# A change to a kernel

A Trainium2 kernel in raw Bass. Each change is traced through the code before it is run; then its result is given, and at the end why.

## The inputs

From the reference program:

~~~python
kernel_name = 'mk_hybrid_d2_jaxref_r8_84f127'
~~~

The reference program's inputs, by name, type and shape:

~~~text
L0_attn_a_x: float32 [2, 1024, 128]
L0_attn_a_x_r: float32 [128]
L0_attn_a_x_w: float32 [128]
L0_attn_a_x_k: float32 [128]
L0_attn_a_x_v: float32 [128]
L0_attn_a_x_a: float32 [128]
L0_attn_a_x_b: float32 [128]
L0_attn_a_x_g: float32 [128]
L0_attn_a_W_r: float32 [128, 128]
L0_attn_a_W_w: float32 [128, 128]
L0_attn_a_W_k: float32 [128, 128]
L0_attn_a_W_v: float32 [128, 128]
L0_attn_a_W_a: float32 [128, 128]
L0_attn_a_W_b: float32 [128, 128]
L0_attn_a_W_g: float32 [128, 128]
L0_attn_a_W_o: float32 [128, 128]
L0_attn_a_b_o: float32 [128]
L0_attn_a_gn_w: float32 [128]
L0_attn_a_gn_b: float32 [128]
L0_attn_b_gamma1: float32 [128]
L0_attn_b_beta1: float32 [128]
L0_attn_b_wq: float32 [128, 16, 8]
L0_attn_b_wk: float32 [128, 16, 8]
L0_attn_b_wv: float32 [128, 16, 8]
L0_attn_b_wo: float32 [16, 8, 128]
L0_attn_b_w1: float32 [128, 512]
L0_attn_b_b1: float32 [512]
L0_attn_b_w2: float32 [512, 128]
L0_attn_b_b2: float32 [128]
L0_ffn_W_router: float32 [128, 4]
L0_ffn_W1: float32 [4, 128, 512]
L0_ffn_b1: float32 [4, 512]
L0_ffn_Wo: float32 [512, 128]
L0_ffn_bo: float32 [128]
L0_ffn_ln_gamma: float32 [128]
L0_ffn_ln_beta: float32 [128]
L1_attn_a_Wq: bfloat16 [1024, 128]
L1_attn_a_bq: bfloat16 [1024]
L1_attn_a_Wk: bfloat16 [1024, 128]
L1_attn_a_bk: bfloat16 [1024]
L1_attn_a_Wv: bfloat16 [1024, 128]
L1_attn_a_bv: bfloat16 [1024]
L1_attn_a_Wo: bfloat16 [128, 1024]
L1_attn_a_bo: bfloat16 [128]
L1_attn_b_in_proj_w: float32 [128, 544]
L1_attn_b_conv_k: float32 [4, 1, 544]
L1_attn_b_conv_b: float32 [544]
L1_attn_b_theta: float32 [1, 1, 32, 8, 1]
L1_attn_b_decay_slopes: float32 [28]
L1_attn_b_anchor_slopes: float32 [4]
L1_attn_b_score_scale: float32 [32]
L1_attn_b_deriv_logits: float32 [3]
L1_attn_b_W_re: float32 [8, 8]
L1_attn_b_W_im: float32 [8, 8]
L1_attn_b_norm_scale: float32 [16]
L1_attn_b_out_proj_w: float32 [256, 128]
L1_ffn_Wq: float32 [128, 2560]
L1_ffn_Wkv: float32 [128, 5120]
L1_ffn_Ws: float32 [128, 40]
L1_ffn_Wd: float32 [128, 40]
L1_ffn_Wo: float32 [64, 640]
~~~

## The kernel

This version passes the check below. Parts that the changes do not touch are left out, as marked.

~~~python
from contextlib import ExitStack, contextmanager
import concourse.bass as bass
import numpy as np
from concourse import mybir
F32 = mybir.dt.float32
BF16 = mybir.dt.bfloat16
ALU = mybir.AluOpType
ACT = mybir.ActivationFunctionType
AX = mybir.AxisListType
P = 128
BATCH = 2
SEQ = 1024
TOKENS = BATCH * SEQ
TILES = TOKENS // P
CHUNK = 512
# ... lines 16 to 30 left out
        before = self.n
# ... lines 32 to 37 left out
class Core:
    def __init__(self, nc, dram, ctx):
# ... lines 40 to 46 left out
        self.banks = ctx.enter_context(nc.psum_tensor("banks", [P, 8, CHUNK], F32))
        self.ps = [self.banks[:, i, :] for i in range(8)]
# ... lines 49 to 55 left out
    def clear(self):
        numbers = sorted(handle.num for handle in self.in_use)
        for first, last in self.runs(numbers):
            self.nc.gpsimd.sem_clear(range(first, last + 1))
# ... lines 60 to 68 left out
def dve_norm(core, step, src, dst, square, stat, eps, var_ready, rstd_ready, turn):
# ... lines 70 to 72 left out
    step(v.tensor_tensor(dst[:], src[:], core.col(stat[:, 0]), ALU.subtract))
# ... lines 74 to 77 left out
    step.eng.wait_ge(rstd_ready, turn)
    return v.tensor_tensor(dst[:], dst[:], core.col(stat[:, 3]), ALU.mult)
def act_rstd(core, act, stat, var_ready, rstd_ready, turn):
    act.wait_ge(var_ready, turn)
# ... lines 82 to 93 left out
def act_tile_rstd(core, act, stat, tiles, var_ready, rstd_ready, turn):
    span = slice(tiles[0], tiles[-1] + 1)
    act.wait_ge(var_ready, turn)
# ... lines 97 to 106 left out
def act_copy_transposed(core, act, dst, full, empty, turn=0):
    for g in range(CHUNKS):
        act.wait_ge(full, turn + g + 1)
# ... lines 110 to 127 left out
def rwkv_stage(core):
    nc, d = core.nc, core.dram
    H, K = 16, 8
    STEPS = 64
# ... lines 132 to 135 left out
    BLOCKS = STEPS // BLOCK
# ... lines 137 to 141 left out
    with ExitStack() as ctx:
# ... lines 143 to 220 left out
        def _(pe):
# ... lines 222 to 229 left out
            def project(i):
                for c in range(CHUNKS):
                    pe.wait_ge(mixed_ready, 4 * i + c + 1)
                    n = use_of(i, c)
                    wait_ring(pe, n)
                    mm(core.ps[n % RING], weights[:, PLACE[ORDER[i]], :], mixed[i % 2][:, chunk_of(c)], start=True,
                       stop=True).then_inc(proj_full, 1)
# ... lines 237 to 260 left out
            for i in range(3):
                project(i)
            lengths()
            project(3)
            project(4)
            spread(0)
            project(5)
# ... lines 268 to 272 left out
            project(6)
# ... lines 274 to 298 left out
            def turn(m):
                pe.wait_ge(wide_ready, m + 1)
                if m >= 2:
                    pe.wait_ge(wide_copied, m - 1)
                for t in range(4):
                    ins = nc.tensor.transpose(core.ps[m % 2][:, t * P:(t + 1) * P], wide[:, group(m)][:, t, :], core.ident[:])
                ins.then_inc(wide_full, 1)
# ... lines 306 to 346 left out
            turn(0)
            turn(1)
# ... lines 349 to 351 left out
            for c in range(PER - 1):
# ... lines 353 to 356 left out
                if c in (1, 2):
                    turn(c + 1)
                elif c in (5, 6):
                    turn(c - 1)
                elif c in (9, 10):
                    turn(c - 3)
# ... lines 363 to 375 left out
        def _(act):
# ... lines 377 to 382 left out
            def place(i):
                n = ORDER[i]
                for c in range(CHUNKS):
                    act.wait_ge(proj_full, 4 * i + c + 1)
                    src = core.ps[use_of(i, c) % RING]
                    if n == "g":
                        dst = g_t[:, chunk_of(c)]
                    else:
                        off = 1 if n == "r" else 0
                        dst = seq[n][:, pieces_of(c), off:off + STEPS]
                        if n in "ab":
                            nc.scalar.activation(square[i][:, chunk_of(c)], src, ACT.Square).then_inc(sq_ready, 1)
                        src = by_piece(src)
                    f, scale = func.get(n, (ACT.Copy, 1.0))
                    nc.scalar.activation(dst, src, f, scale=scale).then_inc(proj_ready, 1)
# ... lines 398 to 404 left out
            for i in range(3):
                place(i)
            act.wait_ge(sq_full, 1)
            nc.scalar.activation(inv[:], core.ps[RING], ACT.Sqrt).then_inc(len_ready, 1)
            for i in range(3, 7):
                place(i)
# ... lines 411 to 429 left out
            def copy_turned(m):
                b, first = m % 2, m // 2 * 4
                dst = core.xt[:, first * P:(first + 4) * P] if b else core.xn[:, first:first + 4, :].rearrange("p t c -> p (t c)")
# ... lines 433 to 493 left out
        def _(dve):
# ... lines 495 to 498 left out
            def normalise(c):
                dve.wait_ge(rstd_ready, c + 1)
                for t in tiles_of(c):
                    ins = v.tensor_scalar(core.xn[:, t, :], core.x[:, t, :], moments[:, t, 0:1], stat[:, 1, t:t + 1], ALU.subtract, ALU.mult)
                ins.then_inc(normed, 1)
            def shift(c):
                dve.wait_ge(xt_copied, c + 1)
                at = c * CHUNK
                first = at + (c % 2 == 0)
                if c % 2 == 0:
                    step.later(v.tensor_scalar(diff[:, at:at + 1], core.xt[:, at:at + 1], -1.0, None, ALU.mult))
                step(v.tensor_tensor(diff[:, first:at + CHUNK], core.xt[:, first - 1:at + CHUNK - 1], core.xt[:, first:at + CHUNK], ALU.subtract))
# ... lines 511 to 588 left out
            last = state[:, 1]
            def widen(m):
                v.tensor_tensor(wide[:, group(m)].rearrange("p n (h k) -> p n h k", k=K), last[:, group(m), K:ROWS].unsqueeze(2).to_broadcast([P, 4, H, K]),
                                head[:].unsqueeze(1).unsqueeze(3).to_broadcast([P, 4, H, K]), ALU.mult).then_inc(wide_ready, 1)
            border = borders[:].rearrange("p (b c) k -> p b c k", b=BATCH)
            own = last.rearrange("p (b c) r -> p b c r", b=BATCH)
# ... lines 595 to 649 left out
def routed_ffn_stage(core, tag):
    nc, d = core.nc, core.dram
    E, I = 4, 512
# ... lines 653 to 656 left out
    with ExitStack() as ctx:
# ... lines 658 to 698 left out
        def _(pe):
# ... lines 700 to 745 left out
            def project(c):
                pe.wait_ge(hidden_ready, 4 * c + 4)
                if c:
                    pe.wait_ge(y_added, c)
                else:
                    pe.wait_ge(rows_in, 4 * 16)
                for t in range(4):
                    for j in range(IB):
                        ins = mm(y_ps[:, t * P:(t + 1) * P], hidden[:, c % 2, j, t * P:(t + 1) * P], wo[:, j, :],
                                 start=(j == 0), stop=(j == IB - 1))
                ins.then_inc(y_full, 1)
# ... lines 757 to 760 left out
            for c in range(CHUNKS):
# ... lines 762 to 765 left out
                else:
                    project(c - 1)
# ... lines 768 to 774 left out
                if more:
                    masks(c + 1, (0, 1))
                    if c:
                        project(c - 1)
                    masks(c + 1, (2, 3))
            project(CHUNKS - 1)
# ... lines 781 to 819 left out
        def _(dve):
# ... lines 821 to 824 left out
            def normalise(c):
                dve.wait_ge(rstd_ready, c + 1)
                for t in tiles_of(c):
                    ins = v.tensor_scalar(core.xn[:, t, :], core.x[:, t, :], moments[:, t, 0:1], stat[:, 1, t:t + 1], ALU.subtract, ALU.mult)
                ins.then_inc(normed, 1)
            def split_bias():
                dve.wait_ge(b1_in, PARTS * 16)
                step(v.tensor_copy(b1_parts[:], b1[:]))
                step(v.tensor_tensor(b1_rest[:], b1[:], b1_parts[:], ALU.subtract))
                step.later(v.tensor_copy(b1_parts[GAP:2 * GAP], b1_rest[GAP:2 * GAP]))
                step(v.tensor_copy(b1_parts[2 * GAP:ROWS], b1_rest[2 * GAP:ROWS]))
                step(v.tensor_tensor(b1_rest[2 * GAP:ROWS], b1_rest[2 * GAP:ROWS], b1_parts[2 * GAP:ROWS], ALU.subtract))
                v.tensor_copy(b1_parts[2 * GAP:ROWS], b1_rest[2 * GAP:ROWS]).then_inc(b1_ready, 1)
            def route(c):
                dve.wait_ge(logits_full, c + 1)
                scores = logits[:, 0:4 * E].rearrange("p (t e) -> p t e", e=E)
                own = hot[:, 4 * c:4 * c + 4]
                step(v.tensor_reduce(best[:], scores, AX.X, ALU.max))
                step(v.tensor_tensor(own[:, :, 0:E], scores, core.col(best[:], E), ALU.is_equal))
                step(v.tensor_scalar(left[:], own[:, :, 0], -1.0, 1.0, ALU.mult, ALU.add))
                for e in range(1, E):
                    step(v.tensor_tensor(own[:, :, e], own[:, :, e], left[:], ALU.mult))
                    if e + 1 < E:
                        step(v.tensor_tensor(left[:], left[:], own[:, :, e], ALU.subtract))
                for part in range(1, PARTS):
                    ins = v.tensor_copy(own[:, :, part * GAP:part * GAP + E], own[:, :, 0:E])
                ins.then_inc(hot_ready, 1)
# ... lines 852 to 861 left out
            def finish(c):
# ... lines 863 to 866 left out
                for t in tiles_of(c):
                    step.later(v.scalar_tensor_tensor(out=y[:, t, :], in0=y[:, t, :], scalar=moments2[:, t, 0:1], in1=gamma[:],
                                                      op0=ALU.subtract, op1=ALU.mult))
# ... lines 870 to 878 left out
            route(0)
# ... lines 880 to 883 left out
            for c in range(CHUNKS):
# ... lines 885 to 889 left out
                if c + 1 < CHUNKS:
                    route(c + 1)
# ... lines 892 to 896 left out
def linear_attention_stage(core):
# ... lines 898 to 904 left out
    with ExitStack() as ctx:
# ... lines 906 to 957 left out
        def _(pe):
# ... lines 959 to 966 left out
            def project(c):
                if c:
                    pe.wait_ge(q_ready, c)
                    pe.wait_ge(k_ready, c)
                    pe.wait_ge(v_ready, c)
                else:
                    pe.wait_ge(qkv_in, 3 * 16)
                pe.wait_ge(ln_copied, c + 1)
                mm(q_ps, wq[:], core.xt[:, chunk_of(c)], start=True, stop=True).then_inc(q_full, 1)
                for t in range(4):
                    at = (4 * c + t) * P
                    ins = mm(k_ps[:, t * P:(t + 1) * P], core.xt[:, at:at + P], wkv[:, 0:P], start=True, stop=True)
                    last = mm(v_ps[:, t * P:(t + 1) * P], core.xt[:, at:at + P], wkv[:, P:2 * P], start=True, stop=True)
                ins.then_inc(k_full, 1)
                last.then_inc(v_full, 1)
# ... lines 982 to 1055 left out
            project(0)
            turn_ln(1)
            project(1)
# ... lines 1059 to 1061 left out
            project(2)
# ... lines 1063 to 1065 left out
            project(3)
# ... lines 1067 to 1165 left out
        def _(dve):
            v = nc.vector
            step = Chain(dve, dve_step)
            def normalise(i, c, dst, src, ready):
                dve.wait_ge(rstd_ready[i], c + 1)
                for t in tiles_of(c):
                    step.later(v.tensor_scalar(dst[:, t, :], src[:, t, :], moments[i][:, t, 0:1], stat[i][:, 1, t:t + 1], ALU.subtract, ALU.mult))
# ... lines 1173 to 1253 left out
class HeadStream:
    T = SEQ // P
# ... lines 1256 to 1260 left out
    def __init__(self, core, ctx, tag, sums):
        nc = self.nc = core.nc
        self.core = core
# ... lines 1264 to 1281 left out
        self.exp_done = sem("exp_done")
# ... lines 1283 to 1298 left out
    def scores(self, pe, j):
        b, t = j // self.T % 2, j % self.T
        if j:
            pe.wait_ge(self.exp_done, 2 * j)
# ... lines 1303 to 1309 left out
    def transpose(self, pe, j):
        pe.wait_ge(self.exp_done, 2 * j + 1)
# ... lines 1312 to 1318 left out
    def subtract(self, pe, j):
        if j == 0:
            pe.wait_ge(self.minus_ready, 1)
        pe.wait_ge(self.r_copied, j + 1)
        self.nc.tensor.matmul(self.home, self.minus[:], self.r_hi[:, j % 2], start=False, stop=True, skip_group_check=True).then_inc(self.r_full, 1)
# ... lines 1324 to 1347 left out
    def act_exp(self, act, j, h):
        act.wait_ge(self.max_ready, 2 * j + h + 1)
        if j >= 2:
            act.wait_ge(self.lo_ready, 2 * (j - 2) + h + 1)
            if h == 0:
                act.wait_ge(self.r_turned, j - 1)
        self.nc.scalar.activation(self.p[:, j % 2, h, :], self.core.banks[:, 2 * h:2 * h + 2, :], ACT.Exp,
                                  bias=self.negmax[:, h:h + 1]).then_inc(self.exp_done, 1)
    def act_hi(self, act, j, h):
        act.wait_ge(self.exp_done, 2 * j + h + 1)
# ... lines 1358 to 1360 left out
    def act_copy(self, act, j):
        act.wait_ge(self.r_turned, j + 1)
        if j >= 2:
            act.wait_ge(self.av_done, 2 * (j - 2) + 1)
        self.nc.scalar.copy(self.r_hi[:, j % 2], self.home).then_inc(self.r_copied, 1)
# ... lines 1366 to 1368 left out
    def pool_lo(self, pool, j, h):
# ... lines 1370 to 1372 left out
        self.nc.gpsimd.tensor_tensor(self.part(self.p_lo, j, h), self.p[:, j % 2, h, 0:self.WIDTH[h]], self.part(self.p_hi, j, h),
                                     ALU.subtract).then_inc(self.lo_ready, 1)
    def turn(self, sp, j, part):
        src, dst, ready = ((self.p_hi, self.t_hi, self.hi_ready), (self.p_lo, self.t_lo, self.lo_ready))[part]
        sp.wait_ge(ready, 2 * j + 2)
        if j >= 2:
            sp.wait_ge(self.av_done, 2 * (j - 2) + 2)
        sp.dma_start(dst[:, j % 2], src[:, j % 2], transpose=True).then_inc(self.turned[j % 2], 16)
    def dve_max(self, dve, j, h):
        dve.wait_ge(self.s_full, 2 * j + h + 1)
        self.nc.vector.tensor_reduce(self.negmax[:, h:h + 1], self.core.banks[:, 2 * h:2 * h + 2, :], AX.XY, ALU.max,
# ... lines 1384 to 1405 left out
    def dve_split_values(self, dve, unit, i):
        dve.wait_ge(self.v_split_hi, 2 * unit + i + 1)
        self.nc.vector.tensor_tensor(self.v_lo[:, unit % 2, self.half(i)], self.v[:, self.half(i)], self.v_hi[:, unit % 2, self.half(i)],
                                     ALU.subtract).then_inc(self.v_split, 1)
class TransferStream:
    T = SEQ // P
# ... lines 1412 to 1415 left out
    def __init__(self, core, ctx, tag, sums):
        nc = self.nc = core.nc
        self.core = core
# ... lines 1419 to 1436 left out
        self.exp_done = sem("exp_done")
# ... lines 1438 to 1452 left out
    def scores(self, pe, j):
        b, t = j // self.T % 2, j % self.T
        if j:
            pe.wait_ge(self.exp_done, 2 * j - 1)
# ... lines 1457 to 1465 left out
    def spent(self, j):
        first = self.pair(j, 1)
        return self.core.banks[:, first:first + 2, :].rearrange("p k n -> p (k n)")[:, 0:2 * self.BY_PE * P]
    def transpose(self, pe, j):
        pe.wait_ge(self.exp_done, 2 * j + 2)
# ... lines 1471 to 1496 left out
    def act_exp(self, act, j, h):
        act.wait_ge(self.max_ready, 2 * j + h + 1)
        if j >= 2:
            act.wait_ge(self.lo_ready, 2 * (j - 2) + h + 1)
            act.wait_ge(self.u_full, j - 1)
        first = self.pair(j, h)
        self.nc.scalar.activation(self.p[:, j % 2, h, :], self.core.banks[:, first:first + 2, :], ACT.Exp,
                                  bias=self.negmax[:, j % 2, h:h + 1]).then_inc(self.exp_done, 1)
    def act_hi(self, act, j, h):
        act.wait_ge(self.exp_done, 2 * j + h + 1)
# ... lines 1507 to 1509 left out
    def act_copy(self, act, j):
        act.wait_ge(self.u_full, j + 1)
        if j >= self.RING:
            act.wait_ge(self.av_done, j - self.RING + 1)
        self.nc.scalar.copy(self.u[:, j % self.RING].rearrange("p g n -> p (g n)"), self.spent(j)).then_inc(self.u_copied, 1)
    def pool_lo(self, pool, j, h):
# ... lines 1516 to 1518 left out
        self.nc.gpsimd.tensor_tensor(self.p_lo[:, j % self.RING, h, :], self.p[:, j % 2, h, 0:self.BY_DMA * P], self.p_hi[:, j % self.RING, h, :],
                                     ALU.subtract).then_inc(self.lo_ready, 1)
    def pool_split(self, pool, j):
# ... lines 1522 to 1524 left out
        self.nc.gpsimd.tensor_tensor(self.u_lo[:, j % self.RING], self.u[:, j % self.RING], self.u_hi[:, j % self.RING],
                                     ALU.subtract).then_inc(self.u_split, 1)
    def turn(self, sp, j, part):
        src, dst, ready = ((self.p_hi, self.t_hi, self.hi_ready), (self.p_lo, self.t_lo, self.lo_ready))[part]
        sp.wait_ge(ready, 2 * j + 2)
        if j >= self.RING:
            sp.wait_ge(self.av_done, j - self.RING + 1)
        sp.dma_start(dst[:, j % self.RING], src[:, j % self.RING].rearrange("p h n -> p (h n)"), transpose=True).then_inc(self.turned[j % self.RING], 16)
    def dve_max(self, dve, j, h):
        dve.wait_ge(self.s_full, 2 * j + h + 1)
        if j >= 2:
            dve.wait_ge(self.exp_done, 2 * (j - 2) + h + 1)
        first = self.pair(j, h)
        self.nc.vector.tensor_reduce(self.negmax[:, j % 2, h:h + 1], self.core.banks[:, first:first + 2, :], AX.XY, ALU.max,
# ... lines 1539 to 1553 left out
    def pool_split_values(self, pool, unit):
        pool.wait_ge(self.v_split_hi, unit + 1)
        self.nc.gpsimd.tensor_tensor(self.v_lo[:, unit % 2], self.v[:], self.v_hi[:, unit % 2], ALU.subtract).then_inc(self.v_split, 1)
def attention_stage(core):
    nc, d = core.nc, core.dram
    PAIRS = 8
    UNITS = PAIRS * BATCH
    tag = "at_"
    with ExitStack() as ctx:
# ... lines 1563 to 1576 left out
        hs = TransferStream(core, ctx, tag, sums=6)
        STEPS = UNITS * hs.T
# ... lines 1579 to 1589 left out
        spare = core.ps[7]
# ... lines 1591 to 1594 left out
        def _(sp):
# ... lines 1596 to 1610 left out
            for j in range(STEPS):
                unit, t = (j - 1) // hs.T, (j - 1) % hs.T
                hs.turn(sp, j, 0)
                if j and t in (1, 3) and unit + 1 < UNITS:
                    exchange(unit + 1, t // 2)
                hs.turn(sp, j, 1)
        @block.tensor
        def _(pe):
# ... lines 1619 to 1623 left out
            def project(unit, n, out):
                pair, b = unit // BATCH, unit % BATCH
                if n < 4:
                    at = b * SEQ + n % 2 * CHUNK
                    for i in range(3):
                        ins = nc.tensor.matmul(out, w[:, n // 2, pair * P:(pair + 1) * P], xt_parts[:, i, at:at + CHUNK],
                                               start=(i == 0), stop=(i == 2))
                    ins.then_inc(proj_full, 1)
                else:
                    for t in range(4):
                        at = b * SEQ + (4 * (n - 4) + t) * P
                        for i in range(3):
                            ins = nc.tensor.matmul(out[:, t * P:(t + 1) * P], xt_parts[:, i, at:at + P],
                                                   w[:, 2, pair * P:(pair + 1) * P], start=(i == 0), stop=(i == 2))
                    ins.then_inc(v_full, 1)
            def project_beside(unit, n):
# ... lines 1640 to 1654 left out
                project(unit, n, spare)
            def output(unit, n):
                pair, b = unit // BATCH, unit % BATCH
                if n == 0:
                    pe.wait_ge(straight_ready, min(unit + 3, UNITS) * 4)
# ... lines 1660 to 1664 left out
                if n >= 1:
                    pe.wait_ge(v_ready, min(2 * unit + 4 + min(n, 2), 2 * UNITS))
# ... lines 1667 to 1670 left out
                for t in range(4):
                    tile = 4 * (n % 2) + t
                    if n < 2:
                        ins = nc.tensor.transpose(spare[:, t * P:(t + 1) * P], hs.o[:, b, tile].rearrange("p h c -> p (h c)"),
                                                  core.ident[:])
                    else:
                        ins = nc.tensor.matmul(spare[:, t * P:(t + 1) * P], o_t[:, tile * P:(tile + 1) * P], wo[:, pair, :],
# ... lines 1678 to 1682 left out
            def for_vector(unit, t):
                if t < 6:
                    if unit + 1 < UNITS:
# ... lines 1686 to 1693 left out
            for n in range(4):
                pe.wait_ge(lo_ready, n % 2 + 1)
                project(0, n, core.ps[n])
            for n in range(4, 6):
                project(0, n, core.ps[n])
# ... lines 1699 to 1717 left out
            for n in range(4):
                output(UNITS - 1, n)
        @block.scalar
        def _(act):
# ... lines 1722 to 1741 left out
            def copy_outputs(unit, n):
                act.wait_ge(ot_full, unit * 2 + n + 1)
                nc.scalar.copy(o_t[:, n * CHUNK:(n + 1) * CHUNK], spare).then_inc(ot_ready, 1)
            hs.act_split_values(act, 0, (v_ready, 2))
            for j in range(STEPS):
# ... lines 1747 to 1749 left out
                if j:
                    hs.act_copy(act, j - 1)
                hs.act_exp(act, j, 0)
                if j and t == 6 and unit + 1 < UNITS:
                    hs.act_split_values(act, unit + 1, (v_ready, (unit + 2) * 2))
                hs.act_hi(act, j, 0)
                hs.act_exp(act, j, 1)
                hs.act_hi(act, j, 1)
            hs.act_copy(act, STEPS - 1)
            for n in range(2):
                copy_outputs(UNITS - 1, n)
        @block.gpsimd
        def _(pool):
# ... lines 1763 to 1777 left out
            for j in range(STEPS):
# ... lines 1779 to 1782 left out
                if unit + 1 < UNITS:
# ... lines 1784 to 1788 left out
        def _(dve):
# ... lines 1790 to 1793 left out
            def normalise(c):
                dve.wait_ge(rstd_ready, c + 1)
                for t in tiles_of(c):
                    ins = v.tensor_scalar(core.xn[:, t, :], core.x[:, t, :], moments[:, t, 0:1], stat[:, 1, t:t + 1], ALU.subtract, ALU.mult)
                ins.then_inc(normed, 1)
            def rest_of(c):
# ... lines 1800 to 1802 left out
                v.tensor_tensor(rest[:, c % 2], core.ps[4 + c], xt_parts[:, 0, chunk_of(c)], ALU.subtract).then_inc(rest_ready, 1)
            def low_part(c):
                dve.wait_ge(mid_ready, c + 1)
                v.tensor_tensor(xt_parts[:, 2, chunk_of(c)], rest[:, c % 2], xt_parts[:, 1, chunk_of(c)], ALU.subtract).then_inc(lo_ready, 1)
# ... lines 1807 to 1824 left out
            def add_outputs(unit, n):
# ... lines 1826 to 1831 left out
                v.tensor_tensor(core.x[:, at:at + 4, :], core.x[:, at:at + 4, :], spare.rearrange("p (t c) -> p t c", c=P),
# ... lines 1833 to 1860 left out
            for j in range(STEPS):
# ... lines 1862 to 1865 left out
                if t < 4 and unit + 1 < UNITS:
                    rotate(unit + 1, t, spare)
                if t in (4, 5) and unit + 1 < UNITS:
                    place_values(unit + 1, t - 4, spare)
# ... lines 1870 to 1875 left out
            for n in range(2):
                add_outputs(UNITS - 1, n)
def expert_attention_stage(core, tag):
    nc, d = core.nc, core.dram
    H, E, D, TOP = 8, 5, 64, 3
    PAIRS = H // 2
    UNITS = PAIRS * BATCH
    ED = E * D
    ROWS_OUT = (P, P, ED - 2 * P)
    T = SEQ // P
    TOTAL = UNITS * T
    LEAD = T + 3
    EARLY = 6 * T + 4 * (LEAD - T)
    with ExitStack() as ctx:
# ... lines 1890 to 1907 left out
        hs = HeadStream(core, ctx, tag, sums=5)
        STEPS = UNITS * T
# ... lines 1910 to 1915 left out
        product_ready = sem("product_ready")
        q_ready, k_ready = sem("q_ready"), sem("k_ready")
        v_ready = sem("v_ready")
        qk_full, qk_ready = sem("qk_full"), sem("qk_ready")
# ... lines 1920 to 1922 left out
        spare, last_bank = core.ps[6:8], lambda k: core.ps[6 + k % 2]
        token_bank, gate_bank = lambda c: core.ps[(0, 1, 6, 7)[c]], lambda c: core.ps[4 + c % 2]
        early_bank = lambda n: core.ps[n % 4 if n < 4 * T else 4 + n % 4]
        def first(j):
            return EARLY + 6 * min(j, TOTAL - LEAD) + 2 * max(0, min(j, TOTAL - T) - (TOTAL - LEAD))
        def kind_of(n):
# ... lines 1929 to 1934 left out
            j = (n - EARLY) // 6 if n < first(TOTAL - LEAD) else TOTAL - LEAD + (n - first(TOTAL - LEAD)) // 2
            i = n - first(j)
            return (j + T, 2, i) if i < 2 else (j + LEAD, (i - 2) // 2, i % 2)
        def last_of(tile, kind):
            if kind == 2:
                return 4 * T + 2 * tile + 1 if tile < T else first(tile - T) + 1
            if tile < T:
                return 4 * tile + 2 * kind + 1
            return 6 * T + 4 * (tile - T) + 2 * kind + 1 if tile < LEAD else first(tile - LEAD) + 2 * kind + 3
# ... lines 1944 to 1957 left out
        def _(sp):
# ... lines 1959 to 1966 left out
            for j in range(STEPS):
                for part in range(2):
                    hs.turn(sp, j, part)
        @block.tensor
        def _(pe):
# ... lines 1972 to 1994 left out
            def project(n, out):
                tile, kind, h = kind_of(n)
                at = row_of(tile) * P
                nc.tensor.matmul(out[:, 0:ED], core.xt[:, at:at + P], w[:, kind * H + tile // (T * BATCH) * 2 + h, :],
                                 start=True, stop=True).then_inc(proj_full, 1)
            def turn(unit, m, out):
                pe.wait_ge(k_ready if m % 2 else q_ready, unit * T + 4 * (m // 2 + 1))
                for t in range(4):
                    ins = nc.tensor.transpose(out[:, t * P:(t + 1) * P], tok[:, m % 2, 4 * (m // 2) + t].rearrange("p h c -> p (h c)"),
                                              core.ident[:])
                ins.then_inc(qk_full, 1)
            def turn_out(k, tile):
                pe.wait_ge(z_ready, STEPS - 2 * T + tile + 1)
                if k >= 2:
                    pe.wait_ge(y_added, k - 1)
                else:
                    pe.wait_ge(product_ready, first(STEPS) // 2)
                for i, n in enumerate(ROWS_OUT):
                    ins = nc.tensor.transpose(last_bank(k)[0:n, i * P:(i + 1) * P], z[:, tile, i * P:i * P + n], core.ident[:])
                ins.then_inc(zt_full, 1)
            def project_out(k, tile):
                pe.wait_ge(zt_ready, k + 1)
                if k == 0:
                    pe.wait_ge(rest_in, 3 * 16)
                for i, n in enumerate(ROWS_OUT):
                    ins = nc.tensor.matmul(last_bank(k)[:, 3 * P:4 * P], z_t[0:n, k % 2, i, :], wo[0:n, i, :], start=(i == 0), stop=(i == 2))
                ins.then_inc(y_full, 1)
            pe.wait_ge(first_in, 16)
            for n in range(4 * T):
                if n >= 4 and n % 2 == 0:
                    pe.wait_ge(product_ready, n // 2 - 1)
                project(n, early_bank(n))
            pe.wait_ge(xt_copied, CHUNKS)
            pe.wait_ge(gates_ready, CHUNKS)
            for m in range(4):
                turn(0, m, core.ps[4 + m])
            pe.wait_ge(qk_ready, 4)
            pe.wait_ge(product_ready, 2 * T)
            hs.scores(pe, 0)
            for n in range(4 * T, EARLY):
                if n >= 4 * T + 4 and n % 2 == 0:
                    pe.wait_ge(product_ready, n // 2 - 1)
                project(n, early_bank(n))
            pe.wait_ge(product_ready, EARLY // 2)
            pe.wait_ge(rest_in, 3 * 16)
# ... lines 2040 to 2060 stand in the diff
                if unit + 1 == UNITS and t > 2:
# ... lines 2062 to 2075 stand in the diff
                    turn_out(k, tile)
            project_out(*done_in(T - 1)[1])
            hs.values(pe, STEPS - 1, 0)
            turn_out(*done_in(T)[0])
            hs.values(pe, STEPS - 1, 1)
            project_out(*done_in(T)[0])
            turn_out(*done_in(T + 1)[0])
            project_out(*done_in(T + 1)[0])
        @block.scalar
        def _(act):
            def copy_tokens(c):
                act.wait_ge(xt_full, c + 1)
                nc.scalar.copy(core.xt[:, c * CHUNK:(c + 1) * CHUNK], token_bank(c)).then_inc(xt_copied, 1)
            def squash(c):
                act.wait_ge(gates_full, c + 1)
                for which in range(2):
                    ins = nc.scalar.activation(gate[:, :, which].rearrange("p r (t h) e -> p t r (h e)", h=2)[:, 4 * c:4 * c + 4],
                                               gate_bank(c)[:, 0:320].rearrange("p (t w r n) -> p t w r n", w=2, r=PAIRS, n=2 * E)[:, :, which],
                                               ACT.Sigmoid)
                ins.then_inc(gates_ready, 1)
            def root(c):
                act_tile_rstd(core, act, stat, range(4 * c, 4 * c + 4), var_ready, rstd_ready, c + 1)
            root(0)
            root(1)
            copy_tokens(0)
            copy_tokens(1)
            root(2)
            root(3)
            squash(0)
            squash(1)
            copy_tokens(2)
            copy_tokens(3)
            squash(2)
            squash(3)
            def place(unit, m, src):
                chunk = slice((m // 2) * CHUNK, (m // 2 + 1) * CHUNK)
                act.wait_ge(qk_full, unit * 4 + m + 1)
                nc.scalar.activation((hs.kt if m % 2 else hs.q)[:, unit % 2, chunk], src, ACT.Copy,
                                     scale=1.0 if m % 2 else float(D) ** -0.5).then_inc(qk_ready, 1)
            def place_out(k):
                act.wait_ge(zt_full, k + 1)
                if k >= 2:
                    act.wait_ge(y_full, k - 1)
                nc.scalar.copy(z_t[:, k % 2, 0:2].rearrange("p j c -> p (j c)"), last_bank(k)[:, 0:2 * P])
                n = ROWS_OUT[2]
                nc.scalar.copy(z_t[0:n, k % 2, 2], last_bank(k)[0:n, 2 * P:3 * P]).then_inc(zt_ready, 1)
            for m in range(4):
                place(0, m, core.ps[4 + m])
            hs.act_minus(act)
            for h in range(2):
                hs.act_exp(act, 0, h)
                hs.act_hi(act, 0, h)
            for i in range(2):
                hs.act_split_values(act, 0, i, (v_ready, T // 2 * (i + 1)))
            for j in range(STEPS):
# ... lines 2131 to 2153 stand in the diff
                    place_out(k)
            for t in (T, T + 1):
                for k, tile in done_in(t):
                    place_out(k)
        @block.gpsimd
        def _(pool):
            g = nc.gpsimd
            hs.fill(pool)
            step = Chain(pool, pool_step)
            for e in range(E):
                ins = g.memset(mask[:, :, :, :, e], float(E - 1 - e))
            ins.then_inc(counts_clear, 1)
            def route(j):
                unit, t = j // T, j % T
                tile = unit % BATCH * T + t
                pool.wait_ge(hs.o_ready, j + 1)
                one, two = (hs.routed[:, j % 2, h].rearrange("p e c -> p (e c)") for h in range(2))
                if unit < BATCH:
                    step(g.tensor_tensor(z[:, tile, :], one, two, ALU.add))
                else:
                    step(g.tensor_tensor(z[:, tile, :], z[:, tile, :], one, ALU.add))
                    step(g.tensor_tensor(z[:, tile, :], z[:, tile, :], two, ALU.add))
                pool.sem_inc(z_ready, 1)
            def sum_queries(tile):
                unit, t = tile // T, tile % T
                if t in (0, 4) and unit:
                    pool.wait_ge(qk_full, unit * 4 - 2 + t // 2)
                pool.wait_ge(product_ready, (last_of(tile, 0) + 1) // 2)
                part = q_product[:, tile % 2]
                step(g.tensor_tensor(part[:, :, 0:2], part[:, :, 0:2], part[:, :, 2:4], ALU.add))
                step(g.tensor_tensor(part[:, :, 0], part[:, :, 0], part[:, :, 1], ALU.add))
                g.tensor_tensor(tok[:, 0, t], part[:, :, 0], part[:, :, 4], ALU.add).then_inc(q_ready, 1)
            def count_duels(pair, k):
                count, beat = mask[:, pair, :, rows_left(pair)], ahead[:, pair, :, rows_left(pair)]
                d = k // 2 + 1
                if k == 0:
                    pool.wait_ge(compared, pair + 1)
                if k % 2 == 0:
                    step(g.tensor_tensor(count[:, :, :, d:E], count[:, :, :, d:E], beat[:, :, :, duels(d)], ALU.add))
                else:
                    step(g.tensor_tensor(count[:, :, :, 0:E - d], count[:, :, :, 0:E - d], beat[:, :, :, duels(d)], ALU.subtract))
                if k == 7:
                    pool.sem_inc(counted, 1)
            def keep(pair):
                pool.wait_ge(limited, pair + 1)
                own = gate[:, pair, :, rows_left(pair)]
                g.tensor_tensor(own, own, mask[:, pair, :, rows_left(pair)], ALU.mult).then_inc(chosen, 1)
            for tile in range(T):
                sum_queries(tile)
            pool.wait_ge(counts_clear, 1)
            for pair in range(2):
                for k in range(8):
                    count_duels(pair, k)
            for pair in range(2):
                keep(pair)
            for tile in range(T, LEAD - 1):
                sum_queries(tile)
            for j in range(STEPS):
                for h in range(2):
                    hs.pool_lo(pool, j, h)
                if j < 18 and j % 9 < 8:
                    count_duels(2 + j // 9, j % 9)
                elif j < 18:
# ... lines 2217 to 2225 stand in the diff
        def _(dve):
            v = nc.vector
            step = Chain(dve, dve_step)
            def moments_of(c):
                tile_moments(core, step, core.x, moments, stat, range(4 * c, 4 * c + 4), 1e-5, var_ready)
            def normalise(c):
                dve.wait_ge(rstd_ready, c + 1)
                for t in range(4 * c, 4 * c + 4):
                    ins = v.tensor_scalar(core.xn[:, t, :], core.x[:, t, :], moments[:, t, 0:1], stat[:, 1, t:t + 1], ALU.subtract, ALU.mult)
                ins.then_inc(normed, 1)
            def choose_first():
                own, count, behind = (t[:, 0, :, 0:2 * T] for t in (gate, mask, lost.rearrange("p (z w n) e -> p z w n e", z=1, w=2)))
                beat = [b.rearrange("p (w n) e -> p w n e", w=2) for b in beats]
                for e in range(E - 1):
                    step.later(v.tensor_tensor(beat[e], own[:, :, :, e:e + 1].to_broadcast([P, 2, 2 * T, E - 1 - e]), own[:, :, :, e + 1:E],
                                               ALU.is_ge))
                step.wait()
                for e in range(E - 1):
                    step.later(v.tensor_reduce(behind[:, :, :, e], beat[e], AX.X, ALU.add))
                for e in range(E - 1):
                    step(v.tensor_tensor(count[:, :, :, e + 1:E], count[:, :, :, e + 1:E], beat[e], ALU.add))
                step(v.tensor_tensor(count[:, :, :, 0:E - 1], count[:, :, :, 0:E - 1], behind, ALU.subtract))
                step(v.tensor_scalar(count, count, float(TOP), None, ALU.is_lt))
                step(v.tensor_tensor(own, own, count, ALU.mult))
            def compare(pair):
                own, beat = gate[:, pair, :, rows_left(pair)], ahead[:, pair, :, rows_left(pair)]
                for d in range(1, E):
                    ins = v.tensor_tensor(beat[:, :, :, duels(d)], own[:, :, :, 0:E - d], own[:, :, :, d:E], ALU.is_ge)
                ins.then_inc(compared, 1)
            def limit(pair):
                dve.wait_ge(counted, pair + 1)
                count = mask[:, pair, :, rows_left(pair)]
                v.tensor_scalar(count, count, float(TOP), None, ALU.is_lt).then_inc(limited, 1)
            def apply_gates(n, bank):
                tile, kind, _ = kind_of(n)
                dve.wait_ge(proj_full, n + 2)
                if kind == 0 and tile % T == 0 and tile // T in (1, 2, 4, 6):
                    dve.wait_ge(chosen, (1, 2, 4, 6).index(tile // T) + 1)
                if tile >= 2:
                    dve.wait_ge((q_ready, k_ready, v_ready)[kind], tile - 1)
                row = 2 * row_of(tile)
                own = gate[:, tile // (T * BATCH), 1 if kind == 0 else 0, row:row + 2, :]
                src = core.banks[:, bank:bank + 2, 0:ED]
                if kind == 0:
                    v.tensor_tensor(q_product[:, tile % 2], src.rearrange("p h (e c) -> p h e c", e=E),
                                    own.unsqueeze(3).to_broadcast([P, 2, E, D]), ALU.mult).then_inc(product_ready, 1)
                else:
                    v.tensor_tensor((k_product if kind == 1 else v_product)[:, tile % 2], src.rearrange("p h (c e) -> p h c e", e=E),
                                    own.unsqueeze(2).to_broadcast([P, 2, D, E]), ALU.mult).then_inc(product_ready, 1)
            def sum_values(tile):
                if tile % 4 == 0 and tile >= T:
                    dve.wait_ge(hs.v_split, tile // 4 - 1)
                dve.wait_ge(product_ready, (last_of(tile, 2) + 1) // 2)
                v.tensor_reduce(hs.v[:, tile % T, :, 0:D], v_product[:, tile % 2], AX.X, ALU.add).then_inc(v_ready, 1)
            def sum_keys(tile):
# ... lines 2281 to 2283 left out
                dve.wait_ge(product_ready, (last_of(tile, 1) + 1) // 2)
                v.tensor_reduce(tok[:, 1, t], k_product[:, tile % 2], AX.X, ALU.add).then_inc(k_ready, 1)
            def route(j):
                unit, t = j // T, j % T
                row = 2 * (unit % BATCH * T + t)
                hs.dve_route(dve, j, mask[:, unit // BATCH, 1, row:row + 2, :], z_ready)
# ... lines 2290 to 2304 left out
            compare(0)
            compare(1)
            for tile in range(T):
                apply_gates(4 * tile, 0)
                if tile:
                    sum_keys(tile - 1)
                apply_gates(4 * tile + 2, 2)
            sum_keys(T - 1)
            compare(2)
            compare(3)
            for h in range(2):
                hs.dve_max(dve, 0, h)
            for tile in range(T):
                n = 4 * T + 2 * tile
                apply_gates(n, 4 + n % 4)
                if tile:
                    sum_values(tile - 1)
                if tile in (4, 6):
                    limit(tile // 2 - 2)
            sum_values(T - 1)
            for tile in range(T, LEAD):
                n = 6 * T + 4 * (tile - T)
                apply_gates(n, 4)
                if tile > T:
                    sum_keys(tile - 1)
                else:
                    for i in range(2):
                        hs.dve_split_values(dve, 0, i)
                apply_gates(n + 2, 6)
            sum_keys(LEAD - 1)
            for j in range(STEPS):
                unit, t = j // T, j % T
# ... lines 2337 to 2347 stand in the diff
                if j + 1 < STEPS:
# ... lines 2349 to 2363 stand in the diff
                    add_out(k, tile)
                if j in (7, 16):
                    limit(2 + j // 9)
            add_out(*done_in(T - 1)[1])
            route(STEPS - 1)
            for t in (T, T + 1):
                for k, tile in done_in(t):
                    add_out(k, tile)
def ssm_stage(core):
    nc, d = core.nc, core.dram
    K, H = 32, 8
    TAPS = 4
    BLOCKS = 2
    UNITS = BLOCKS * BATCH
    VALUES, GATES, SCORES = 0, 2 * P, 4 * P
    TURN_HI = 6.28125
    TURN_LO = 2 * np.pi - TURN_HI
    ROUND = 1.5 * 2.0 ** 23
    tag = "ss_"
    with ExitStack() as ctx:
        sb = lambda name, shape, dt=F32: ctx.enter_context(nc.sbuf_tensor(tag + name, shape, dt))
        sem = lambda name: core.semaphore(ctx, tag + name)
        w_in, taps = sb("w_in", [P, 4 * P + K]), sb("taps", [P, TAPS, 4 * P + K])
        w_tap = sb("w_tap", [P, TAPS, 4 * P + K])
        xt_pad = sb("xt_pad", [P, BATCH, SEQ + TAPS])
        bias, bias_s = sb("bias", [P, 4]), sb("bias_s", [P, 1])
        theta, turn_bias = sb("theta", [P, BLOCKS]), sb("turn_bias", [P, BLOCKS])
        scale, scaled_bias = sb("scale", [P, 1]), sb("scaled_bias", [P, 1])
        slopes, logits, mix = sb("slopes", [P, 8]), sb("logits", [P, 3]), sb("mix", [P, 8])
        w_rep, norm, head = sb("w_rep", [P, 2, H]), sb("norm", [P, 2]), sb("head", [P, 16])
        w_diag, w_out = sb("w_diag", [P, 2, P]), sb("w_out", [P, BLOCKS, P])
        spread, gather = sb("spread", [P, BLOCKS, P]), sb("gather", [P, BLOCKS, K])
# ... lines 2396 to 2403 left out
        cos = [sb(f"cos{n}", [P, SEQ]) for n in range(UNITS)]
        sin = [sb(f"sin{n}", [P, SEQ]) for n in range(UNITS)]
        num = [[sb(f"num{n}{i}", [P, SEQ]) for i in range(2)] for n in range(UNITS)]
        gate = [sb(f"gate{n}", [P, SEQ]) for n in range(UNITS)]
# ... lines 2408 to 2428 left out
        pair = lambda i: core.banks[:, 2 * i:2 * i + 2, :].rearrange("p k n -> p (k n)")
# ... lines 2430 to 2435 left out
        def _(sp):
# ... lines 2437 to 2441 left out
            pairs = ((slopes[:, 0:1], d["ss_slopes"]), (logits[:], d["ss_logits"].partition_broadcast(P)),
# ... lines 2443 to 2448 left out
            assert len(pairs) == CONSTS
            for dst, src in pairs:
# ... lines 2451 to 2453 left out
        def _(pe):
# ... lines 2455 to 2529 left out
            def spread_factor(n):
                pe.wait_ge(spread_used, UNITS + n)
# ... lines 2532 to 2557 left out
            def project(out, b, tiles):
                for t in tiles:
                    for j in range(BLOCKS):
                        ins = mm(out[t // 4][:, (t % 4) * P:(t % 4 + 1) * P], gate[BLOCKS * b + j][:, t * P:(t + 1) * P],
                                 w_out[:, j, :], start=(j == 0), stop=(j == BLOCKS - 1))
                ins.then_inc(out_full, 1)
# ... lines 2564 to 2598 left out
            project(core.ps[4:6], 0, range(8))
            for half in range(2):
                spread_last_factors(half)
            for half in range(2):
                pe.wait_ge(gated, 3 + half)
                project((core.ps[4], core.ps[6]), 1, range(4 * half, 4 * half + 4))
# ... lines 2605 to 2730 left out
        def _(dve):
# ... lines 2732 to 2735 left out
            def normalise(c):
                dve.wait_ge(rstd_ready, c + 1)
                for t in tiles_of(c):
                    ins = v.tensor_scalar(core.xn[:, t, :], core.x[:, t, :], moments[:, t, 0:1], stat[:, 1, t:t + 1], ALU.subtract, ALU.mult)
# ... lines 2740 to 2770 left out
            def apply_gate(n, at):
# ... lines 2772 to 2774 left out
                dve.wait_ge(spread_full, UNITS + n + 1)
# ... lines 2776 to 2782 left out
            def apply_last_factors(half):
                part = slice(half * CHUNK, (half + 1) * CHUNK)
                dve.wait_ge(spread_full, UNITS + BLOCKS + half + 1)
# ... lines 2786 to 2799 left out
            def small_exponents():
# ... lines 2801 to 2803 left out
                step.later(v.tensor_scalar(mix[:, 0:3], logits[:], mix[:, 3:4], None, ALU.subtract))
# ... lines 2805 to 2881 left out
        core = Core(nc, dram, ctx)
# ... lines 2883 to 2974 left out
~~~

## The check

Each version is built for the chip and then run in the instruction-level simulator with its race detector on. The run must end, and the outputs must be finite and agree with the reference within bounds. A version can fail by a data race, a semaphore race, a deadlock, NaN or inf, wrong values, a read of memory that it has not written, or a refusal by the build. The simulator fills memory that was never written with NaN and refuses most reads of bytes that still belong to an earlier tile. The race detector takes semaphore waits and drains, with what follows from them, as order. Queue order serves between TensorE's matmuls and transposes, except in the row-tile case below; on another engine it does not order a compute instruction's write after an earlier compute instruction's read, whatever the distance. It also counts as data races, when nothing orders them, two engines on one PSUM bank and 32-partition quadrant, reads included; two matmuls from different row tiles of one tiling mode into one bank and quadrant; and two Pool instructions in which different Q7 cores both read or both write the same 16 partitions, the cores being counted from each operand's start partition. A wait on an engine's compute instruction covers its earlier compute instructions. Most reads of SBUF or PSUM bytes last written under another tensor's name are refused, padding included.

## Change 1, to the kernel above

~~~diff
--- before.py
+++ after.py
@@ -2040,21 +2040,25 @@
             for j in range(STEPS):
                 unit, t = j // T, j % T
                 turning = t in (2, 6) and unit + 1 < UNITS
-                def beside(k):
-                    n = first(j) + 2 * k
-                    if n < first(j + 1):
-                        pe.wait_ge(product_ready, n // 2)
-                        for h in range(2):
-                            project(n + h, spare[h])
+                pairs = (first(j + 1) - first(j)) // 2
                 finishing = done_in(t) if unit + 1 == UNITS else ()
+                def both_heads(k, banks):
+                    for h in range(2):
+                        project(first(j) + 2 * k + h, banks[h])
                 if j == STEPS - T:
                     pe.wait_ge(product_ready, first(STEPS) // 2)
-                beside(0)
+                if t in (3, 7) and unit + 1 < UNITS:
+                    pe.wait_ge(qk_ready, (unit + 1) * 4 + t // 4 * 2 + 2)
+                if pairs:
+                    pe.wait_ge(product_ready, first(j) // 2 - (1 if j and first(j) - first(j - 1) == 6 else 0))
+                    both_heads(0, spare)
                 if j + 1 < STEPS:
-                    if t in (3, 7) and unit + 1 < UNITS:
-                        pe.wait_ge(qk_ready, (unit + 1) * 4 + t // 4 * 2 + 2)
+                    if pairs:
+                        pe.wait_ge(product_ready, first(j) // 2)
                     hs.scores(pe, j + 1)
-                beside(1)
+                if pairs == 3:
+                    pe.wait_ge(product_ready, first(j) // 2 + 1)
+                    both_heads(1, spare)
                 hs.transpose(pe, j)
                 for k, tile in finishing[0:1]:
                     turn_out(k, tile)
@@ -2062,14 +2066,19 @@
                     project_out(*done_in(t - 1)[1])
                 if j:
                     hs.values(pe, j - 1, 0)
-                beside(2)
-                hs.subtract(pe, j)
                 if turning:
-                    pe.wait_ge(hs.exp_done, 2 * j + 3)
+                    pe.wait_ge(product_ready, first(j) // 2 + min(pairs, 2))
                     for i in range(2):
-                        turn(unit + 1, t // 4 * 2 + i, core.ps[i])
+                        turn(unit + 1, t // 4 * 2 + i, spare[i])
+                if unit + 1 == UNITS:
+                    hs.subtract(pe, j)
                 if j:
                     hs.values(pe, j - 1, 1)
+                if pairs == 3:
+                    pe.wait_ge(hs.exp_done, 2 * j + 3)
+                    both_heads(2, core.ps[0:2])
+                if unit + 1 < UNITS:
+                    hs.subtract(pe, j)
                 for k, tile in finishing[0:1]:
                     project_out(k, tile)
                 for k, tile in finishing[1:2]:
@@ -2131,23 +2140,26 @@
                 unit, t = j // T, j % T
                 last = j + 1 == STEPS
                 finishing = done_in(t) if unit + 1 == UNITS else ()
-                hs.act_copy(act, j)
+                if unit + 1 == UNITS:
+                    hs.act_copy(act, j)
                 for k, tile in finishing[0:1]:
                     place_out(k)
                 if not last:
                     hs.act_exp(act, j + 1, 0)
+                if unit + 1 < UNITS:
+                    hs.act_copy(act, j)
+                if t in (2, 6) and unit + 1 < UNITS:
+                    for i in range(2):
+                        place(unit + 1, t // 4 * 2 + i, core.ps[6 + i])
                 if not last:
                     hs.act_hi(act, j + 1, 0)
+                if not last:
+                    hs.act_exp(act, j + 1, 1)
                 if t == 0 and unit:
                     hs.act_split_values(act, unit, 1, (v_ready, (unit + 1) * T))
                 if t == 4 and unit + 1 < UNITS:
                     hs.act_split_values(act, unit + 1, 0, (v_ready, (unit + 1) * T + T // 2))
-                if not last:
-                    hs.act_exp(act, j + 1, 1)
                 hs.act_rest(act, j)
-                if t in (2, 6) and unit + 1 < UNITS:
-                    for i in range(2):
-                        place(unit + 1, t // 4 * 2 + i, core.ps[i])
                 if not last:
                     hs.act_hi(act, j + 1, 1)
                 for k, tile in finishing[1:2]:
@@ -2217,9 +2229,7 @@
                     keep(2 + j // 9)
                 if j + LEAD - 1 < TOTAL:
                     sum_queries(j + LEAD - 1)
-                if 2 <= j <= STEPS - T:
-                    route(j - 2)
-                if j >= STEPS - T:
+                if j:
                     route(j - 1)
             route(STEPS - 1)
         @block.vector
@@ -2337,11 +2347,11 @@
                 def beside(k):
                     n = first(j) + 2 * k
                     if n < first(j + 1):
-                        apply_gates(n, 6)
+                        apply_gates(n, 0 if k == 2 else 6)
                 finishing = done_in(t) if unit + 1 == UNITS else ()
                 beside(0)
-                if 2 <= j <= STEPS - T:
-                    route(j - 2)
+                if j + T < TOTAL:
+                    sum_values(j + T)
                 if j + 1 < STEPS:
                     hs.dve_max(dve, j + 1, 0)
                 beside(1)
@@ -2349,15 +2359,13 @@
                     hs.dve_max(dve, j + 1, 1)
                 if unit + 1 == UNITS and t > 2:
                     add_out(*done_in(t - 1)[1])
-                beside(2)
                 if t == 0 and unit:
                     hs.dve_split_values(dve, unit, 1)
                 if t == 4 and unit + 1 < UNITS:
                     hs.dve_split_values(dve, unit + 1, 0)
-                if j + T < TOTAL:
-                    sum_values(j + T)
-                if j >= STEPS - T:
+                if j:
                     route(j - 1)
+                beside(2)
                 if j + LEAD < TOTAL:
                     sum_keys(j + LEAD)
                 for k, tile in finishing[0:1]:
~~~

### Trace

1. Hunks in order.
- PE, head of the loop: `beside` gives way to `pairs` and `both_heads`. Pair 0 and pair 1 go to `spare` (banks 6, 7). Waits on `product_ready` are rewritten, and the `qk_ready` wait moves ahead of pair 0.
- PE, tail: `turn` moves from banks 0, 1 to 6, 7. Pair 2 moves to banks 0, 1 behind `exp_done`. `subtract` follows `values(j-1, 1)` and pair 2, except in the last unit.
- ACT: `act_copy(j)` follows `act_exp(j+1, 0)` outside the last unit. `place` comes earlier and reads banks 6, 7. `act_exp(j+1, 1)` precedes the value splits.
- Pool: `route(j-1)` for all j ≥ 1.
- DVE: pair 2 is read at bank 0. `sum_values` moves to the front, `route(j-1)` runs at every j ≥ 1, and `beside(2)` follows it.

2. Numbers. T=8, TOTAL=STEPS=64, LEAD=11, EARLY=60. first(0)=60, first(1)=66, first(53)=378, then 380, 382, 384 at 54, 55, 56. So `pairs` is 3 for j ≤ 52, 1 for 53 to 55, and 0 from 56. The projection order on PE stays pair 0, 1, 2, and so does the DVE order. The counts `proj_full >= n + 2` and `product_ready` therefore keep their meaning.

3. Can pair 0 overwrite a spare bank still being read? At j=1 the wait is 33-1=32. Counts 31 and 32 are pairs 0 and 1 of step 0, the only pairs of that step in banks 6, 7. At j=53 it is 189-1=188, pair 1 of step 52. At j=54 the difference is 2, so the wait is the full 190, pair 0 of step 53. At j=0 it is 30, all early pairs. Pair 1 waits `first(j) // 2 + 1`, the read of pair 0. These close.

4. Can `turn` in banks 6, 7 meet a reader or a later writer? At j=2, first=72 and the wait is 36+2=38, pair 1 of that step. At j=54 `min(pairs, 2)` is 1 and the wait is 191, its only pair. `place` then waits `qk_full` before reading bank 6+i. At t=3 PE waits `qk_ready` 4+0+2=6, and at t=7 it waits 8, now before pair 0. At j=55 the same wait runs. The final `turn_out(0)` comes later, behind `product_ready` 192. Only one engine at a time is on each of these banks.

5. Can pair 2 in banks 0, 1 destroy scores? `pe.wait_ge(hs.exp_done, 2 * j + 3)` at j=0 asks for 3, which is exp(1, 0). That exp reads banks 0, 1 and itself waited for `max_ready` 3, so both the DVE and ACT reads are past. Exp(1, 1) reads banks 2, 3. Next, `scores(j+1)` waits `product_ready >= first(j) // 2`: at j=1 that is 33, the pair 2 of step 0 that DVE read at bank 0. At j=53 it is 189, pair 2 of step 52, and from 54 on no such pair precedes. `project` writes columns 0:320 and DVE reads 0:320.

6. Does the later `subtract` lose its accumulation? It is `start=False` onto `home`, and `values(j-1, 1)` now stands between `transpose(j)` and it. The Trainium skill's PSUM page says that a first matmul of a group clears the written bits of its whole bank on the 32-partition quadrants it writes. The bank of `home` and the body of `values` are left out. Scores use 0-3, spare is 6, 7, and the constructor names `sums=5`. That leaves bank 4 for `home`, and pair 2 touches only banks 0, 1. Both parts of `values` writing bank 5 is consistent with `sums=5`, but the lines are not printed. No printed line shows a clear of `home`.

7. Do PE and ACT form a cycle? ACT step j: exp(j+1, 0) needs scores(j+1), whose PE waits are exp(j, 1) from ACT step j-1 and pair 2 from DVE step j-1. `act_copy(j)` needs `transpose(j)`, which PE reaches after pair 1. `place` needs `turn`, after `values(j-1, 0)`. The inputs that name j-1 come from act_hi(j-1, 1), pool_lo(j-1), the transposing DMA and act_rest(j-1), all earlier turns. `act_rest(j)` needs `subtract(j)`, behind exp(j+1, 0) and `act_copy(j)`, both already issued on ACT. No edge points back. In step 56 copy(56) comes first and needs transpose(56), which needs no later ACT instruction. The home-reuse wait in `transpose` is left out. The old ACT order also put exp(j, 1) before `act_rest(j-1)`, so the printed exp waits never covered that reuse and the change removes no such cover.

8. Does DVE block? Step j: pair 0; `sum_values(j+8)`; max(j+1, 0); pair 1; max(j+1, 1); split; `route(j-1)`; pair 2; `sum_keys`. Route(j-1) needs values(j-1, 0) and (j-1, 1), which PE issues before its pair 2. PE needs only pair 1 of this step by then. Pair 2 of PE needs exp(j+1, 0), which needs max(j+1, 0), already past. The kind-0 apply of tile j+11 waits `q_ready` j+10, which is sum_queries(j+9) in Pool step j-1. That one waits for pair 1 of step j-2. Free of a cycle.

9. `sum_values` moved ahead of the splits: is v overwritten early? At j=4 tile 12 waits `v_split` 2, the two initial splits. At j=8 tile 16 waits 3, from split(1, 0) at j=4, and writes half 0, while split(1, 1) of that step reads half 1. At j=12 tile 20 waits 4, given at j=8. ACT's split at j=8 waits `v_ready` 16, and tile 15 is summed at j=7. At j=4 it waits 12, and tile 11 is summed at j=3. Each sum also waits for its own product, count first(j)/2+1, and each apply to `v_product` waits `v_ready` tile-1. Holds.

10. Routes. Both Pool and DVE run 0..62 in the loop and 63 after it, each once. Pool waits `o_ready` j for route(j-1), produced in DVE step j. Pool step j has already issued pool_lo(j), so exp(j+2) is not starved. DVE's route(j-1) reuses `routed[:, (j-1) % 2]`, freed by Pool route(j-3) in Pool step j-2. The wait inside `dve_route` is left out, though even a wait for route(j-2) is met by Pool step j-1. At j=7 `limit(2)` needs count_duels(2, 7) in Pool step 7, which stands before route(6). At j=16 the same holds.

11. Masks for the earlier routes: route(0) at j=1 reads pair 0, finished by `choose_first` or `limit(0)`. DVE waited `chosen` 1 at tile 8, so the limit write is ordered. Pair 1 is read from j=17, after `chosen` 2 at tile 16 (j=5).

12. `tok` for the turns: at j=2 turn(1, 0) and turn(1, 1) wait counts 12. Tile 11 is summed for queries in Pool step 1 and for keys in DVE step 0 (before the loop the last is LEAD-1, which is 10). At j=6 tile 15 comes from Pool step 5 and DVE step 4. Present.

13. ACT reuse of SBUF: exp(j+1, 1) waits `lo_ready` 2(j-1)+2, past the readers of that p half except the transposes, which read head 0 and are covered by `r_turned`. `act_copy` keeps its wait on `av_done` 2(j-2)+1. The moved calls carry their waits with them.

14. Forecast: no fault found. The riskiest new access is pair 2 in banks 0, 1, closed before it by `exp_done, 2 * j + 3` and after it by `product_ready, first(j) // 2` ahead of `scores`. The remaining doubt is the unseen bodies of `values` and `transpose` around `home`. The version should pass.

Verdict before the run: it passes the check (chance of passing: 85 in 100).

### Result

The version passed the check. It also gave the right result on a Trainium2 chip.

## Why change 1 passed

A near version failed with a data race:

~~~text
PsumBankConflict: PSUM bank conflict (core 0): PE WRITE(banks) and the earlier Activation READ(banks) both use PSUM bank 6, partitions 0-31, and nothing orders them: the earlier instruction is Activation instruction #1061 and engine PE is only synchronized with Activation instructions through #1060.
Prior Instruction I-26969 : ACT Activation wait:S[g0_qk_full]>=5 out=[dt.float32@g0_q_set+1024:[[2048, 128], [1, 512]]] in=[dt.float32@banks_set+3072:[[4096, 128], [1, 512]], 0, 0.125, 0] func=ActivationFunctionType.Copy  update:S[g0_qk_ready]++1
[cut]
~~~

From that version to this one:

~~~diff
--- before.py
+++ after.py
@@ -2048,10 +2048,10 @@
                 if j == STEPS - T:
                     pe.wait_ge(product_ready, first(STEPS) // 2)
+                if t in (3, 7) and unit + 1 < UNITS:
+                    pe.wait_ge(qk_ready, (unit + 1) * 4 + t // 4 * 2 + 2)
                 if pairs:
                     pe.wait_ge(product_ready, first(j) // 2 - (1 if j and first(j) - first(j - 1) == 6 else 0))
                     both_heads(0, spare)
                 if j + 1 < STEPS:
-                    if t in (3, 7) and unit + 1 < UNITS:
-                        pe.wait_ge(qk_ready, (unit + 1) * 4 + t // 4 * 2 + 2)
                     if pairs:
                         pe.wait_ge(product_ready, first(j) // 2)
~~~

The easiest place to break is the handover of banks 6 and 7 from the turned tiles back to the projections. At t=2 and t=6 PE writes them with `turn(unit + 1, t // 4 * 2 + i, spare[i])`, and ACT reads them in `place(unit + 1, t // 4 * 2 + i, core.ps[6 + i])`. The next PE writer is pair 0 of the following step, `both_heads(0, spare)`. Its `product_ready` wait covers only DVE reads and says nothing of ACT. The line that keeps it right is `pe.wait_ge(qk_ready, (unit + 1) * 4 + t // 4 * 2 + 2)`, placed ahead of pair 0: at j=3 it asks for 6, which both `place` copies of step 2 supply.

The near version had that wait only after pair 0, in front of `hs.scores(pe, j + 1)`. Its message names a PE write and the ACT copy waiting `qk_full` >= 5, the first `place` of unit 1, both in bank 6, with PE synchronized only through #1060 while the copy is #1061. The rule, two engines on one bank and quadrant need an order, comes from the message and the Trainium skill's PSUM page. In the kernel before the change the turned tiles used banks 0 and 1, whose next PE writer came after this wait, so the late place was enough.

The trace in hindsight. The forecast was right. Step 4 decided it: it gives the `qk_ready` values 6 and 8 and notes the wait stands before pair 0, which is exactly what the near version lacked.

Step 13 says of the transposes that they "read head 0 and are covered by `r_turned`". The body of `transpose` is left out, but the printed waits agree with this: `transpose` waits `exp_done` at `2 * j + 1`, which covers only head 0 of step j, and `act_exp` waits `r_turned` only for `h == 0`. The DMA in `turn` of `HeadStream` reads `p_hi` and `p_lo`, not `p`.

Step 6 guessed the banks of `home` and `values`. The pass settles, for the simulator, that the later `subtract` keeps its sum, and the chip run also gave the right result.

To carry over. When a PSUM handoff moves to banks that another producer also uses, check that the wait on the handoff's reader stands before that producer's first write, not just before the old banks' next writer.
